# A change to a kernel

A Trainium2 kernel in raw Bass. Each change is traced through the code before it is run; then its result is given, and at the end why.

## The inputs

From the reference program:

~~~python
kernel_name = 'mk_decoder_preln_d1_seqx_r8_f1b4e3'
~~~

The reference program's inputs, by name, type and shape:

~~~text
x: float32 [32, 128, 128]
ctx_1024: float32 [32, 128, 128]
L0_attn_Wq: float32 [128, 128]
L0_attn_bq: float32 [128]
L0_attn_Wk: float32 [128, 128]
L0_attn_bk: float32 [128]
L0_attn_Wv: float32 [128, 128]
L0_attn_bv: float32 [128]
L0_attn_Wo: float32 [128, 128]
L0_attn_bo: float32 [128]
L0_xattn_Wq: float32 [128, 128]
L0_xattn_bq: float32 [128]
L0_xattn_Wk: float32 [128, 128]
L0_xattn_bk: float32 [128]
L0_xattn_Wv: float32 [128, 128]
L0_xattn_bv: float32 [128]
L0_ffn_centroids: float32 [8, 128]
L0_ffn_w1: float32 [8, 128, 512]
L0_ffn_b1: float32 [8, 512]
L0_ffn_w2: float32 [8, 512, 128]
L0_ffn_b2: float32 [8, 128]
L0_ffn_gamma: float32 [8, 128]
L0_ffn_beta: float32 [8, 128]
~~~

## The kernel

This version passes the check below. Parts that the changes do not touch are left out, as marked.

~~~python
import numpy as np
import concourse.bass as bass
from concourse import mybir
from contextlib import ExitStack
def preln_decoder_kernel(nc, T, out):
    F32 = mybir.dt.float32
    BF16 = mybir.dt.bfloat16
    I32 = mybir.dt.int32
    U32 = mybir.dt.uint32
    ALU = mybir.AluOpType
    ACT = mybir.ActivationFunctionType
    AX = mybir.AxisListType
    ds = bass.ds
    B, S, D = T["x"].shape
    E, _, F = T["w1"].shape
    H, HD = 16, 8
    G = 4
    NG = B // G
    GS = G * S
# ... lines 20 to 24 left out
    NTILE = B * S // 128 + E - 1
    NTC = NTILE + 1
# ... lines 27 to 29 left out
    SELF_SCALE = 1.0 / float(np.sqrt(D))
    HEAD_SCALE = 1.0 / float(np.sqrt(HD))
# ... lines 32 to 38 left out
    with ExitStack() as stack:
        def sb(name, shape, dt=F32):
            return stack.enter_context(nc.sbuf_tensor(name, shape, dt))
# ... lines 42 to 66 left out
        moments = [sb(f"moments_{i}", [128, G, 2]) for i in range(3)]
        var_eps = [sb(f"var_eps_{i}", [128, G]) for i in range(3)]
        rstd = [sb(f"rstd_{i}", [128, G]) for i in range(3)]
        centred = sb("centred", [128, GS])
# ... lines 71 to 98 left out
        x2 = sb("x2", [128, 2 * GS])
        feats = sb("feats", [128, GS])
        feats_t = sb("feats_t", [128, GS])
        var2 = sb("var2", [128, G])
        rstd2 = sb("rstd2", [128, G])
        pay = sb("pay", [128, G, PAY])
        aff = sb("aff", [128, B, E])
        aff_max = sb("aff_max", [128, G])
        aff_exp = sb("aff_exp", [128, G])
# ... lines 108 to 113 stand in the diff
        all_ones = sb("all_ones", [128, 128], BF16)
        tile_expert = sb("tile_expert", [128, NTC], I32)
        gather_idx = sb("gather_idx", [128, NTC], I32)
        scatter_idx = sb("scatter_idx", [128, NTC], I32)
        room = {"q": [q_stack[:, :].bitcast(F32), 0], "k": [k_stack[:, :].bitcast(F32), 0]}
        def carve(which, n, dt=F32):
            words = n if dt == F32 or dt == I32 else n // 2
            ap, at0 = room[which]
            room[which][1] = at0 + words
            assert at0 + words <= H * GS
            piece = ap[:, at0:at0 + words]
            return piece if dt == F32 else piece.bitcast(dt)
        ffn_row = [carve("q", PAY) for _ in range(RING)]
        ffn_row_t = [carve("k", D) for _ in range(2)]
        ffn_hid = [carve("q", F) for _ in range(2)]
        ffn_relu = [carve("q", F) for _ in range(2)]
        ffn_y = [carve("q", D) for _ in range(2)]
        ffn_out = [x_in[:, (E + n) * D:(E + n + 1) * D] for n in range(RING)]
        beta_cols = self_room[:, 0:E * 128]
# ... lines 133 to 138 stand in the diff
        s2_bank = ps("s2_bank", [128, 1024])
        pv_bank = ps("pv_bank", [128, 1024])
        self_bank = ps("self_bank", [128, 512])
        cross_bank = ps("cross_bank", [128, 512])
        hmax_bank = s1_bank[:, 512:576].bitcast(BF16)
        AFF = 896
        names = """x_loaded ctx_loaded qk_loaded vo_loaded cross_loaded ffn_loaded consts_made sel_made
            ln0_stats ln0_moments ln0_var ln0_rstd ln0_centred xn_ready
            ln1_stats ln1_moments ln1_var ln1_rstd ln1_centred xn2_ready
            ln2_stats ln2_moments ln2_var ln2_rstd ln2_centred feats_ready
            xn_transposed xn_t_ready q_done q_ready k_done k_ready v_done v_ready scores_done scores_ready
            topk_step neg_max_ready self_exp probs_ready inv_ready probs_n_ready probs_transposed probs_t_ready
            attn_done x_bo_ready x1_ready x1_bv_ready
            xn2_transposed xn2_t_ready xq_done xq_ready xq_rest_ready xq_part1 xq_split xq_stored xq_stacked
            ctx_transposed ctx_t_ready xk_done xk_ready xk_rest_ready xk_part1 xk_split xk_stored xk_stacked xv_done xv_ready ones_made
            s1_done s1_max hmax_step hmax_split hmax_transposed hmax_t_ready s2_done s2_exp pv_done
            wsum_inv_ready attended_ready x2_ready
# ... lines 156 to 162 stand in the diff
        s = {n: sem(n) for n in names}
        row_gathered = [sem(f"row_gathered_{r}") for r in range(RING)]
        row_scattered = [sem(f"row_scattered_{r}") for r in range(RING)]
        block = stack.enter_context(nc.Block())
        N_QK = 16 * 4
        N_VO = 16 * 4
        N_CROSS = 16 * 9
        N_FFN = 16 * (2 * E + 2)
        def wait_alone(eng, semaphore, n):
            eng.wait_ge(semaphore, n)
            if not isinstance(n, int):
                eng.nop(nofuse=True)
        def at(t, start, n, p=128):
            return t[0:p, ds(start, n)]
        def grouped(ap):
            return ap.rearrange("p (g n) -> p g n", g=G)
        def spread(ap, shape):
            return ap.to_broadcast(shape)
        def passes(eng, run):
            for g in range(-3, 2):
                run(g)
            with eng.Fori(2, NG - 4) as g:
                run(g)
            for g in range(NG - 4, NG + 1):
                run(g)
        def stages(g):
            if not isinstance(g, int):
                return True, True, True, True
# ... lines 191 to 196 stand in the diff
        eb = lambda ap: ap.rearrange("p (e b) -> p e b", b=B)
        chosen = carve("k", B * E)
        most = carve("k", B)
        counts = carve("k", 2 * E * B)
        running = carve("k", E * B)
        per_expert = carve("k", E)
        passed = carve("k", E * B)
        tiles_of = carve("k", E)
        tiles_end = carve("k", E)
        shift_of = carve("k", E)
        ones_f = carve("k", E * B)
        slot = carve("k", B)
# ... lines 209 to 215 stand in the diff
        expert_f = carve("k", NTC)
# ... lines 217 to 223 stand in the diff
                step[0] += 1
# ... lines 225 to 231 stand in the diff
            link(dve.tensor_tensor(be(chosen), aff[:, :, :], spread(most.rearrange("p (b a) -> p b a", a=1), [128, B, E]),
                                   ALU.is_equal))
            link(dve.tensor_scalar(per_expert, iota_f[:, 0:E], -1.0, float(E), ALU.mult, ALU.add))
            link(dve.tensor_tensor(be(chosen), be(chosen), spread(per_expert.rearrange("p (a e) -> p a e", a=1), [128, B, E]),
                                   ALU.mult))
            link(dve.tensor_reduce(most, be(chosen), AX.X, ALU.max))
            link(dve.tensor_tensor(onehot.rearrange("p (e b) -> p b e", b=B), be(chosen),
                                   spread(most.rearrange("p (b a) -> p b a", a=1), [128, B, E]), ALU.is_equal))
            dve.memset(ones_f, 1.0).then_inc(s["onehot_ready"], 1)
            dve.wait_ge(s["counts_done"], 1)
            link(dve.tensor_copy(counts, s1_bank[:, 0:2 * E * B]))
            total = counts[:, E * B:2 * E * B]
            dve.wait_ge(s["onehot_ready"], 1)
            link(dve.tensor_tensor_scan(running, ones_f, total, 0.0, ALU.mult, ALU.add))
            link(dve.tensor_reduce(per_expert, eb(total), AX.X, ALU.add))
            link(dve.tensor_scalar(chosen[:, 0:B], iota_f[:, 0:B], 128.0, None, ALU.mult))
            link(dve.tensor_tensor(eb(passed), spread(per_expert.rearrange("p (e a) -> p e a", a=1), [128, E, B]),
                                   spread(chosen[:, 0:B].rearrange("p (a b) -> p a b", a=1), [128, E, B]), ALU.is_gt))
            link(dve.tensor_reduce(tiles_of, eb(passed), AX.X, ALU.add))
            link(dve.tensor_tensor_scan(tiles_end, ones_f[:, 0:E], tiles_of, 0.0, ALU.mult, ALU.add))
            link(dve.tensor_tensor(shift_of, tiles_end, tiles_of, ALU.subtract))
            link(dve.scalar_tensor_tensor(shift_of, shift_of, 128.0, per_expert, ALU.mult, ALU.add))
            link(dve.tensor_tensor(shift_of, shift_of, eb(running)[:, :, B - 1], ALU.subtract))
            link(dve.tensor_tensor(running, running, total, ALU.subtract))
            link(dve.tensor_tensor(running, running, counts[:, 0:E * B], ALU.add))
            link(dve.tensor_tensor(eb(running), eb(running), spread(shift_of.rearrange("p (e a) -> p e a", a=1), [128, E, B]),
                                   ALU.add))
# ... lines 259 to 296 stand in the diff
                step(t // RING, t % RING)
            with eng.Fori(1, NTILE // RING) as i:
                for r in range(RING):
                    step(i, r)
            for t in range(NTILE // RING * RING, last):
                step(t // RING, t % RING)
        def tile(i, r, ahead):
            t = RING * i + r + ahead
            return t, (r + ahead) % RING, not isinstance(i, int) or 0 <= t < NTILE
        def expert_of(eng, t):
            col = tile_expert[0:1, t:t + 1] if isinstance(t, int) else tile_expert[0:1, ds(t, 1)]
# ... lines 308 to 320 stand in the diff
            pe.wait_ge(s["experts_ready"], 1)
            pe.wait_ge(s["b1_ready"], E)
            pe.wait_ge(s["w1_scaled"], E)
            def step(i, r):
                t, k, there = tile(i, r, 1)
                if there:
# ... lines 327 to 330 left out
                    pe.transpose(cross_bank[:, 0:128], ffn_row[k][:, 0:D], ident[:, :]).then_inc(s["row_transposed"], 1)
# ... lines 332 to 342 left out
                if there:
# ... lines 344 to 348 left out
                    for c in range(FC):
                        m = pe.matmul(bank[:, 0:D], ffn_relu[k % 2][:, c * 128:(c + 1) * 128],
                                      at(w2, e * (FC * D) + c * D, D), start=c == 0, stop=c == FC - 1)
                    m.then_inc(s["y_done"], 1)
            tiles(pe, step, -1, NTILE + 1)
        def ffn_vector(dve):
            def step(i, r):
                t, k, there = tile(i, r, 1)
                if there:
# ... lines 358 to 362 left out
                    dve.tensor_tensor(by_chunk(ffn_hid[k % 2]), by_chunk(s1_bank[:, (k % 2) * F:(k % 2 + 1) * F]),
                                      spread(at(b1_cols, e * FC, FC).rearrange("p (c a) -> p c a", a=1), [128, FC, 128]),
                                      ALU.add).then_inc(s["hid_ready"], 1)
                t, k, there = tile(i, r, 0)
                if there:
# ... lines 368 to 370 left out
                    dve.tensor_tensor(ffn_y[k % 2], bank[:, 0:D], at(b2_rows, e * D, D), ALU.add).then_inc(s["y_biased"], 1)
# ... lines 372 to 375 left out
                    dve.scalar_tensor_tensor(ffn_out[k], ffn_y[k % 2], ffn_row[k][:, 2 * D:2 * D + 1], ffn_row[k][:, D:2 * D],
                                             ALU.mult, ALU.add).then_inc(s["result_ready"], 1)
            tiles(dve, step, -1, NTILE)
        def ffn_scalar(act):
            def step(i, r):
                t, k, there = tile(i, r, 1)
                if there:
# ... lines 383 to 385 left out
                    act.activation(ffn_row_t[k % 2], cross_bank[:, 0:128], ACT.Copy).then_inc(s["row_t_ready"], 1)
                t, k, there = tile(i, r, 2)
                if there:
                    e = expert_of(act, t)
                    if not isinstance(i, int) or t >= 2:
                        act.wait_ge(s["hid_done"], t - 1)
                    act.activation(ffn_w1[k % 2], at(w1, e * F, F), ACT.Copy).then_inc(s["w1_picked"], 1)
                t, k, there = tile(i, r, 0)
                if there:
                    act.wait_ge(s["hid_ready"], t + 1)
# ... lines 396 to 410 stand in the diff
                    pool.indirect_dma_start(out=ffn_row[k], out_offset=None, in_=rows,
                                            in_offset=bass.IndirectOffsetOnAxis(ap=gather_idx[:, t:t + 1].bitcast(U32), axis=0))\
                        .then_inc(row_gathered[k], 16)
                if old >= 0:
                    pool.indirect_dma_start(out=out_rows,
                                            out_offset=bass.IndirectOffsetOnAxis(ap=scatter_idx[:, old:old + 1].bitcast(U32), axis=0),
# ... lines 417 to 422 left out
        def _(sp):
            def load_x(g):
                sp.dma_start(grouped(at(x_in, (g % 4) * GS, GS)),
# ... lines 426 to 440 left out
            def store(g, name, parts, scratch, reads):
                for a in range(NPART):
# ... lines 443 to 446 left out
                    sp.dma_start(scratch[:, a, :, :], parts[:, a, :]).then_inc(s[name + "_stored"], 16)
            def stack_parts(g, name, scratch, stacked, pieces):
# ... lines 449 to 453 left out
                for row, a, n in pieces:
                    src = scratch[:, a:a + n, :, :].rearrange("h c d t -> (c d) h t")
                    dst = stacked[row * HD:(row + n) * HD, ds(half(g) * H * GS, H * GS)]
                    sp.dma_start(dst.rearrange("p (h t) -> p h t", h=H), src).then_inc(s[name + "_stacked"], 16)
            def load_biases():
                wait_alone(sp, s["attn_done"], NG)
                wait_alone(sp, s["x_bo_ready"], NG)
                sp.dma_start(b1_cols[:, :], T["b1_t"]).then_inc(s["ffn_loaded"], 16)
                sp.dma_start(b2_rows, T["b2"].rearrange("e d -> (e d)").partition_broadcast(128)).then_inc(s["ffn_loaded"], 16)
            def run(g):
                has_f, has_c, has_e, has_s = stages(g)
                if isinstance(g, int) and g + 5 < NG:
# ... lines 466 to 469 left out
                if not isinstance(g, int) or 0 <= g + 1 < NG:
                    stack_parts(g + 1, "xk", k_scratch, k_stack, K_PIECES)
                    stack_parts(g + 1, "xq", q_scratch, q_stack, Q_PIECES)
                if not isinstance(g, int) or 0 < g + 3 < NG:
# ... lines 474 to 478 left out
                if isinstance(g, int) and g == NG - 3:
                    load_biases()
                if has_f:
                    wait_alone(sp, s["pay_ready"], g)
# ... lines 483 to 487 left out
            def load_ffn():
                for e in range(E):
                    sp.dma_start(at(w1, e * F, F), T["w1"][e, :, :]).then_inc(s["ffn_loaded"], 16)
                    sp.dma_start(at(w2, e * FC * D, FC * D).rearrange("p (c d) -> p c d", c=FC),
                                 T["w2"][e, :, :].rearrange("(c p) d -> p c d", c=FC)).then_inc(s["ffn_loaded"], 16)
            for g in range(-3, NG - 5):
# ... lines 494 to 496 left out
            with sp.Fori(NG - 5, NG - 3) as g:
                run(g)
            for g in range(NG - 3, NG):
                run(g)
            run(NG)
        def norm_stats(dve, n, src, base, g, ready, count):
# ... lines 503 to 505 left out
            for b in range(G):
                dve.bn_stats(stats[n][:, b, :], at(src, base + b * S, S)).then_inc(s[f"ln{n}_stats"], 1)
        def norm_moments(dve, n, g):
            for b in range(G):
                wait_alone(dve, s[f"ln{n}_stats"], G * g + b + 1)
                dve.bn_aggr(moments[n][:, b, :], stats[n][:, b, :]).then_inc(s[f"ln{n}_moments"], 1)
            dve.wait_ge(s[f"ln{n}_moments"], G * g + G)
            dve.tensor_scalar(var_eps[n][:, :], moments[n][:, :, 1], EPS, None, ALU.add).then_inc(s[f"ln{n}_var"], 1)
        def norm_rstd(pool, n, g):
            wait_alone(pool, s[f"ln{n}_var"], g + 1)
            pool.tensor_tensor(rstd[n][:, :], var_eps[n][:, :], minus_half[:, :], ALU.pow).then_inc(s[f"ln{n}_rstd"], 1)
        def norm_apply(pool, n, g, src, centred_buf, dst, done):
            shape = [128, G, S]
            pool.tensor_tensor(grouped(centred_buf), grouped(src), spread(moments[n][:, :, 0:1], shape),
                               ALU.subtract).then_inc(s[f"ln{n}_centred"], 1)
            wait_alone(pool, s[f"ln{n}_centred"], g + 1)
            wait_alone(pool, s[f"ln{n}_rstd"], g + 1)
            pool.tensor_tensor(grouped(dst), grouped(centred_buf),
                               spread(rstd[n][:, :].rearrange("p (g a) -> p g a", a=1), shape),
                               ALU.mult).then_inc(s[done], 1)
        @block.gpsimd
        def _(pool):
# ... lines 528 to 534 left out
            def later_constants():
                pool.memset(head_sel[:, :, :], 0.0).then_inc(s["consts_made"], 1)
                pool.memset(xv[:, :], 1.0).then_inc(s["ones_made"], 1)
                pool.memset(hmax_parts[:, :], 0.0).then_inc(s["ones_made"], 1)
                pool.memset(earlier[:, :], 1.0).then_inc(s["consts_made"], 1)
                pool.memset(all_ones[:, :], 1.0).then_inc(s["consts_made"], 1)
                pool.iota(iota_i[:, :], pattern=[[1, 128]], base=0, channel_multiplier=0).then_inc(s["consts_made"], 1)
                pool.iota(place_i[:, :], pattern=[[0, 1]], base=1, channel_multiplier=1).then_inc(s["consts_made"], 1)
                wait_alone(pool, s["consts_made"], 10)
# ... lines 544 to 549 stand in the diff
                    if i > 0:
                        wait_alone(pool, s["sel_made"], i)
                    pool.affine_select(out=head_sel[:, :, :], in_=head_sel[:, :, :], compare_op=ALU.not_equal, fill=1.0,
                                       base=-H * i, pattern=[[-1, H], [0, 128]], channel_multiplier=1)\
                        .then_inc(s["sel_made"], 1)
            def split_rest(g, name, full, rest, parts):
                wait_alone(pool, s[name + "_ready"], 2 * g + 2)
                if name == "xq":
                    wait_alone(pool, s["xk_split"], g + 1)
                elif later(g, 1):
                    wait_alone(pool, s["xq_split"], g)
                pool.tensor_tensor(rest[:, :], full[:, :], parts[:, 0, :], ALU.subtract).then_inc(s[name + "_rest_ready"], 1)
            def split_last(g, name, rest, parts):
                wait_alone(pool, s[name + "_part1"], g + 1)
                pool.tensor_tensor(parts[:, 2, :], rest[:, :], parts[:, 1, :], ALU.subtract).then_inc(s[name + "_split"], 1)
            def add_attended(g, j):
                n = G * g + j
                wait_alone(pool, s["attended_ready"], n + 1)
                pool.tensor_tensor(at(x2, half(g) * GS + j * S, S), at(x1_bv, (g % 4) * GS + j * S, S),
                                   attended[:, (j % 2) * S:(j % 2 + 1) * S], ALU.add).then_inc(s["x2_ready"], 1)
            def first_norm(h):
# ... lines 571 to 575 left out
                norm_apply(pool, 0, h, at(x_in, (h % 4) * GS, GS), centred[:, :], xn[:, :], "xn_ready")
            def scale_w1(e):
                wait_alone(pool, s["b1_done"], e + 1)
                pool.tensor_scalar(w1[:, e * F:(e + 1) * F], w1[:, e * F:(e + 1) * F], gamma_t[:, e:e + 1], 1.0,
                                   ALU.mult, ALU.mult).then_inc(s["w1_scaled"], 1)
            def run(g):
                has_f, has_c, has_e, has_s = stages(g)
                f, e, h = g - 1, g + 2, g + 3
                if isinstance(g, int) and g == NG - 1:
# ... lines 585 to 589 left out
                if has_f:
                    add_attended(f, 3)
                if not isinstance(g, int) or 0 <= e - 1 < NG:
                    split_last(e - 1, "xq", rest, xq_parts)
                if has_e:
                    if later(e, 1):
                        wait_alone(pool, s["x1_ready"], e)
                    pool.tensor_tensor(grouped(x_bo[:, :]), grouped(at(x_in, (e % 4) * GS, GS)),
                                       spread(bo_rows[:, :].rearrange("p (a n) -> p a n", a=1), [128, G, S]),
                                       ALU.add).then_inc(s["x_bo_ready"], 1)
                    split_rest(e, "xk", xk, rest, xk_parts)
                if has_c:
                    if later(g, 2):
                        wait_alone(pool, s["pay_ready"], g - 1)
                    add_attended(g, 0)
                if has_e:
                    split_last(e, "xk", rest, xk_parts)
                if has_f:
# ... lines 608 to 624 stand in the diff
                    wait_alone(pool, s["rstd2_step"], 3 * f + 2)
                    pool.tensor_scalar(var2[:, :], rstd2[:, :], 1.0, EPS, ALU.mult, ALU.add).then_inc(s["rstd2_step"], 1)
                    wait_alone(pool, s["rstd2_step"], 3 * f + 3)
# ... lines 628 to 634 stand in the diff
                    add_attended(g, 2)
                if isinstance(g, int) and g == NG - 1:
                    for expert in range(E // 2, E):
                        scale_w1(expert)
                if has_e:
                    pool.tensor_tensor(grouped(at(x1_bv, (e % 4) * GS, GS)), grouped(x1[:, :]),
                                       spread(xbv_rows[:, :].rearrange("p (a n) -> p a n", a=1), [128, G, S]),
                                       ALU.add).then_inc(s["x1_bv_ready"], 1)
                if has_f:
                    wait_alone(pool, s["rstd2_ready"], f + 1)
                    pool.tensor_tensor(pay[:, :, 0:D], grouped(feats[:, :]),
                                       spread(rstd2[:, :].rearrange("p (g a) -> p g a", a=1), [128, G, S]),
                                       ALU.mult).then_inc(s["pay_ready"], 1)
                if not isinstance(g, int) or h + 1 < NG:
# ... lines 649 to 660 left out
        def _(dve):
# ... lines 662 to 665 left out
            def topk(g, r):
                for b in range(G):
# ... lines 668 to 670 left out
                    elif r > 0:
                        wait_alone(dve, s["topk_step"], 32 * g + 8 * (r - 1) + 4 + b + 1)
                    dve.max(best8[:, b, r, :], at(src, b * S, S)).then_inc(s["topk_step"], 1)
                for b in range(G):
                    src = scores if r == 0 else left
                    wait_alone(dve, s["topk_step"], 32 * g + 8 * r + b + 1)
                    dve.match_replace(at(left, b * S, S), best8[:, b, r, :], at(src, b * S, S), TAKEN)\
# ... lines 678 to 684 left out
            def hmax_split(g, j):
# ... lines 686 to 689 left out
                parts = [hmax_parts[:, i * 128 + a * H:i * 128 + (a + 1) * H] for a in range(2)]
                maxima = neg_hmax[:, i * H:(i + 1) * H]
                dve.tensor_copy(parts[0], maxima).then_inc(s["hmax_step"], 1)
                dve.wait_ge(s["hmax_step"], n + 1)
                dve.tensor_tensor(parts[1], maxima, parts[0], ALU.subtract).then_inc(s["hmax_split"], 1)
            def normalise(g, j):
# ... lines 696 to 702 left out
                dve.tensor_tensor(attended[:, i * S:(i + 1) * S].rearrange("p (h d) -> p h d", d=HD), pv[:, :, 0:HD],
                                  spread(wsum_inv[:, :].rearrange("p (h a) -> p h a", a=1), [128, H, HD]),
                                  ALU.mult).then_inc(s["attended_ready"], 1)
            def next_maxima(g, j, u):
                g2, j2 = (g, j + 1) if j + 1 < G else (g + 1, 0)
                if isinstance(g2, int) and not 0 <= g2 < NG:
# ... lines 709 to 713 left out
            def expert_bias(g, n):
                if isinstance(g, int) and NG - 2 <= g < NG:
                    expert = (g - (NG - 2)) * (E // 2) + n
# ... lines 717 to 720 left out
                    dve.tensor_tensor(place, self_bank[:, 0:F].rearrange("p (c n) -> p c n", c=FC)[:, :, 0], place, ALU.add).then_inc(s["b1_ready"], 1)
            def run(g):
                has_f, has_c, has_e, has_s = stages(g)
                f, e, h = g - 1, g + 2, g + 3
                if isinstance(g, int) and g == NG - 2:
                    dve.wait_ge(s["attn_done"], NG)
                    dve.tensor_copy(beta_cols.rearrange("p (e n) -> p e n", e=E),
                                    spread(beta_t[:, :].rearrange("p (e a) -> p e a", a=1), [128, E, 128]))\
                       .then_inc(s["beta_made"], 1)
                if not isinstance(g, int) or h + 1 < NG:
                    first_norm(h + 1)
                if isinstance(g, int) and g == -3:
                    dve.wait_ge(s["vo_loaded"], N_VO)
                    dve.tensor_copy(bv_cols[:, :], spread(bv_col[:, 0:1], [128, 128])).then_inc(s["bv_made"], 1)
                    dve.wait_ge(s["wvo_done"], 1)
                    dve.tensor_copy(wvo_t[:, :], cross_bank[:, 0:D]).then_inc(s["wvo_ready"], 1)
                    dve.tensor_copy(bvo_rows[:, :], cross_bank[:, D:2 * D]).then_inc(s["wvo_ready"], 1)
# ... lines 738 to 740 left out
                if has_f:
                    normalise(f, 3)
                if has_e:
# ... lines 744 to 746 left out
                    dve.tensor_scalar(neg_max[:, :], best8[:, :, 0, 0], -SELF_SCALE, None, ALU.mult)\
# ... lines 748 to 752 left out
                if has_e:
# ... lines 754 to 756 left out
                    for b in range(G):
                        dve.wait_ge(s["self_exp"], G * e + b + 1)
                        dve.scalar_tensor_tensor(at(probs, b * S, S), at(left, b * S, S), TAKEN, at(expd, b * S, S),
                                                 ALU.is_equal, ALU.mult, accum_out=prob_sum[:, b:b + 1])\
# ... lines 761 to 766 left out
                    for b in range(G):
                        dve.tensor_scalar(at(probs_n, b * S, S), at(probs, b * S, S), prob_inv[:, b:b + 1], 0.0,
                                          ALU.mult, ALU.max).then_inc(s["probs_n_ready"], 1)
                expert_bias(g, 0)
                if has_c:
                    normalise(g, 0)
                    next_maxima(g, 1, 0)
                if has_f:
                    norm_stats(dve, 2, x2, half(f) * GS, f, "x2_ready", G * g)
# ... lines 776 to 781 stand in the diff
                    dve.wait_ge(s["attn_done"], e + 1)
                    dve.wait_ge(s["x_bo_ready"], e + 1)
                    if later(e, 1):
                        dve.wait_ge(s["x1_bv_ready"], e)
                    dve.tensor_tensor(x1[:, :], cross_bank[:, :], x_bo[:, :], ALU.add).then_inc(s["x1_ready"], 1)
                    norm_stats(dve, 1, x1, 0, e, "x1_ready", e + 1)
# ... lines 788 to 796 left out
                if has_s:
# ... lines 798 to 801 left out
                    dve.tensor_tensor(grouped(at(v, half(h) * GS, GS)), grouped(self_bank[:, :]),
                                      spread(bvo_rows[:, :].rearrange("p (a n) -> p a n", a=1), [128, G, S]),
                                      ALU.add).then_inc(s["v_ready"], 1)
                if has_f:
# ... lines 806 to 816 left out
                if has_f:
# ... lines 818 to 827 left out
                if has_f:
                    dve.wait_ge(s["aff_exp_ready"], g)
                    dve.tensor_scalar(aff_den[:, :], aff_exp[:, :], 1.0, None, ALU.add).then_inc(s["aff_den_ready"], 1)
                expert_bias(g, 3)
                if has_f:
# ... lines 833 to 839 left out
        def _(act):
# ... lines 841 to 847 left out
            def evacuate(dst, bank, done, count, ready, bias=None):
                act.wait_ge(s[done], count)
                if bias is None:
                    act.activation(dst, bank, ACT.Copy).then_inc(s[ready], 1)
                else:
                    act.activation(dst, bank, ACT.Identity, bias=bias_cols[:, bias:bias + 1]).then_inc(s[ready], 1)
            def exps(g, j, u):
# ... lines 855 to 858 left out
                act.activation(weights[:, u, :], s2_bank[:, (u % 2) * GS:(u % 2 + 1) * GS], ACT.Exp,
                               scale=HEAD_SCALE).then_inc(s["s2_exp"], 1)
# ... lines 861 to 865 left out
            def part0(g, name, parts, bias):
                act.activation(parts[:, 0, :], cross_bank[:, :], ACT.Identity, bias=bias_cols[:, bias:bias + 1])\
                   .then_inc(s[name + "_ready"], 1)
            def part1(g, name, rest, parts):
                act.wait_ge(s[name + "_rest_ready"], g + 1)
                act.activation(parts[:, 1, :], rest[:, :], ACT.Copy).then_inc(s[name + "_part1"], 1)
            def run(g):
                has_f, has_c, has_e, has_s = stages(g)
                e, h = g + 2, g + 3
                def step(n, before, after):
# ... lines 876 to 879 left out
                    after()
                    g2, j2 = (g, n // 2 + 1) if n // 2 + 1 < G else (g + 1, 0)
                    if n % 2 == 1 and has_c and not (isinstance(g2, int) and not 0 <= g2 < NG):
                        hmax_out(g2, j2)
                def context():
# ... lines 885 to 887 left out
                    if has_e:
                        evacuate(ctx_t[:, :], cross_bank[:, :], "ctx_transposed", e + 1, "ctx_t_ready")
                def keys_and_weights():
                    if not isinstance(g, int) or 0 <= e - 1 < NG:
                        part1(e - 1, "xq", rest, xq_parts)
                    if has_e:
# ... lines 894 to 896 left out
                        evacuate(xk[:, :], cross_bank[:, :], "xk_done", e + 1, "xk_ready", 3)
# ... lines 898 to 901 left out
                        for b in range(G):
                            act.activation(at(expd, b * S, S), at(scores, b * S, S), ACT.Exp, bias=neg_max[:, b:b + 1],
                                           scale=SELF_SCALE).then_inc(s["self_exp"], 1)
                def values():
                    if has_e:
# ... lines 907 to 909 left out
                        act.activation(at(xv, (e % 4) * G * H * HC, G * H * HC)
                                       .rearrange("p (n c) -> p n c", c=HC)[:, :, 0:HD],
                                       cross_bank[:, :].rearrange("p (n c) -> p n c", c=HD), ACT.Copy)\
# ... lines 913 to 919 left out
                def probs_out():
                    if has_e:
                        evacuate(probs_t[:, :], cross_bank[:, :], "probs_transposed", e + 1, "probs_t_ready")
# ... lines 923 to 931 left out
                def feats_out():
                    if has_f:
                        evacuate(feats_t[:, :], cross_bank[:, :], "feats_transposed", g, "feats_t_ready")
                def xn2_out():
                    if has_e:
                        evacuate(xn2_t[:, :], cross_bank[:, :], "xn2_transposed", e + 1, "xn2_t_ready")
                def cross_queries():
                    if has_e:
# ... lines 940 to 942 left out
                        evacuate(xq[:, :], cross_bank[:, :], "xq_done", e + 1, "xq_ready", 2)
                        part0(e, "xq", xq_parts, 2)
                def affinity_exp():
                    if has_f:
# ... lines 947 to 949 left out
                        act.activation(aff_exp[:, :], aff_max[:, :], ACT.Exp, scale=-1.0).then_inc(s["aff_exp_ready"], 1)
# ... lines 951 to 965 left out
        def _(pe):
            def transposed(src, bank, g, ready, count, done):
                pe.wait_ge(s[ready], count)
                for b in range(G):
                    m = pe.transpose(bank[:, b * S:(b + 1) * S], src(b), ident[:, :])
                m.then_inc(s[done], 1)
# ... lines 972 to 974 left out
            def stack_at(g, j, h):
                return half(g) * H * GS + h * GS + j * S
            def s1(g, j, u):
# ... lines 978 to 985 left out
                for i in range(4):
                    o = stack_at(g, j, 4 * u + i)
                    m = pe.matmul(s1_bank[:, (u % 2) * GS + i * S:(u % 2) * GS + (i + 1) * S], at(q_stack, o, S),
                                  at(k_stack, o, S), start=True, stop=True)
                m.then_inc(s["s1_done"], 1)
            def s2(g, j, u):
# ... lines 992 to 996 left out
                for i in range(4):
                    o = stack_at(g, j, 4 * u + i)
                    to = s2_bank[:, (u % 2) * GS + i * S:(u % 2) * GS + (i + 1) * S]
                    pe.matmul(to, at(k_stack, o, S), at(q_stack, o, S), start=True, stop=False)
# ... lines 1001 to 1008 left out
            def pv(g, j, u):
# ... lines 1010 to 1017 left out
                for i in range(4):
                    h = u * 4 + i
                    m = pe.matmul(pv_bank[:, (j % 2) * 512 + h * HC:(j % 2) * 512 + (h + 1) * HC],
                                  weights[:, u, i * S:(i + 1) * S],
                                  at(xv, (g % 4) * G * H * HC + (j * H + h) * HC, HC), start=True, stop=True)
                m.then_inc(s["pv_done"], 1)
            def run(g):
                has_f, has_c, has_e, has_s = stages(g)
                e, h, f = g + 2, g + 3, g - 1
                def step(n, before, after):
# ... lines 1028 to 1030 left out
                    ahead = not isinstance(g2, int) or 0 <= g2 < NG
                    if has_c and u == 0:
                        s2(g, j, u)
                        s2(g, j, u + 1)
                    if ahead and has_c:
                        for w in (u, u + 1):
                            s1(g2, j2, w)
# ... lines 1038 to 1046 stand in the diff
                        pv(g, j, u + 1)
                def context():
                    if isinstance(g, int) and g == -2:
                        pe.wait_ge(s["cross_loaded"], N_CROSS)
                        pe.wait_ge(s["wvo_ready"], 2)
                    if has_e:
                        pe.wait_ge(s["ctx_loaded"], 16 * (e + 1))
                        if later(e, 1):
                            pe.wait_ge(s["xq_ready"], 2 * e)
                        transposed(lambda b: ctx_in[:, b * S:(b + 1) * S], cross_bank, e, "consts_made", 10,
                                   "ctx_transposed")
                def cross_keys():
                    if has_e:
                        project(cross_bank, xwk_t, ctx_t, "ctx_t_ready", e + 1, "xk_done")
                def cross_values():
                    if has_e:
                        pe.wait_ge(s["xk_ready"], 2 * e + 2)
                        for b in range(G):
                            m = pe.matmul(cross_bank[:, b * D:(b + 1) * D], ctx_t[:, b * S:(b + 1) * S], xwv_t[:, :],
# ... lines 1066 to 1075 left out
                def probs_rows():
                    if has_e:
                        pe.wait_ge(s["xv_ready"], e + 1)
                        transposed(lambda b: probs_n[:, b * S:(b + 1) * S], cross_bank, e, "probs_n_ready", G * e + G,
                                   "probs_transposed")
                def attention():
                    if has_e:
                        pe.wait_ge(s["probs_t_ready"], e + 1)
                        pe.wait_ge(s["v_ready"], e + 1)
                        for b in range(G):
                            m = pe.matmul(cross_bank[:, b * D:(b + 1) * D], probs_t[:, b * S:(b + 1) * S],
                                          at(v, half(e) * GS + b * D, D), start=True, stop=True)
# ... lines 1088 to 1095 left out
                        for b in range(G):
                            m = pe.matmul(self_bank[:, b * S:(b + 1) * S], q_t[:, b * S:(b + 1) * S],
                                          k_t[:, b * S:(b + 1) * S], start=True, stop=True)
                        m.then_inc(s["scores_done"], 1)
                def feats_rows():
                    if has_f:
                        if has_e:
# ... lines 1103 to 1109 stand in the diff
                        pe.wait_ge(s["scores_ready"], h + 1)
                        if isinstance(h, int) and h == 0:
                            pe.wait_ge(s["wvo_ready"], 2)
                        for b in range(G):
                            m = pe.matmul(self_bank[:, b * D:(b + 1) * D], xn_t[:, b * S:(b + 1) * S], wvo_t[:, :],
                                          start=True, stop=True)
                        m.then_inc(s["v_done"], 1)
                def affinities():
                    if has_f:
# ... lines 1119 to 1125 left out
                def xn2_rows():
                    if has_e:
                        pe.wait_ge(s["x1_ready"], e + 1)
                        if has_f:
                            pe.wait_ge(s["feats_t_ready"], f + 1)
                        transposed(lambda b: xn2[:, b * S:(b + 1) * S], cross_bank, e, "xn2_ready", e + 1,
                                   "xn2_transposed")
                def cross_queries():
                    if has_e:
                        project(cross_bank, xwq_t, xn2_t, "xn2_t_ready", e + 1, "xq_done")
                def expert_bias(n):
                    if isinstance(g, int) and NG - 2 <= g < NG:
                        expert = (g - (NG - 2)) * (E // 2) + n
# ... lines 1139 to 1152 left out
                if isinstance(g, int) and g == -3:
                    pe.wait_ge(s["vo_loaded"], N_VO)
                    pe.matmul(cross_bank[:, 0:D], wv[:, :], wo_t[:, :], start=True, stop=True)
                    pe.wait_ge(s["bv_made"], 1)
                    pe.matmul(cross_bank[:, D:2 * D], bv_cols[:, :], wo_t[:, :], start=True, stop=True)\
# ... lines 1158 to 1201 left out
~~~

## The check

Each version is built for the chip and then run in the instruction-level simulator with its race detector on. The run must end, and the outputs must be finite and agree with the reference within bounds. A version can fail by a data race, a semaphore race, a deadlock, NaN or inf, wrong values, a read of memory that it has not written, or a refusal by the build. The simulator fills memory that was never written with NaN and refuses most reads of bytes that still belong to an earlier tile.

## Change 1, to the kernel above

~~~diff
--- before.py
+++ after.py
@@ -108,6 +108,7 @@
         aff_den = sb("aff_den", [128, G])
         iota_i = sb("iota_i", [128, 128], I32)
         iota_f = sb("iota_f", [128, 128])
+        iota_bf = sb("iota_bf", [128, 128], BF16)
         place_i = sb("place_i", [128, 1], I32)
         place_f = sb("place_f", [128, 1])
         earlier = sb("earlier", [128, 128], BF16)
@@ -133,6 +134,7 @@
         ffn_w1 = [self_room[:, E * 128 + n * F:E * 128 + (n + 1) * F] for n in range(2)]
         b2_rows = x_in[:, 0:E * D]
         lo_hot = carve("k", B * 128, BF16)
+        apart = self_room[:, 8 * GS:8 * GS + 8 * 128]
         hi_hot = carve("k", B * 2 * NTC, BF16)
         onehot = carve("k", E * B, BF16)
         s1_bank = ps("s1_bank", [128, 1024])
@@ -156,7 +158,7 @@
             feats_transposed feats_t_ready aff_done aff_ready aff_max_ready aff_exp_ready aff_den_ready alpha_ready
             rstd2_step rstd2_ready base_ready pay_ready pay_stored bv_made xk_zeroed xq_zeroed wvo_done wvo_ready
             beta_made b1_done b1_ready w1_scaled iota_made
-            route_step onehot_ready counts_done slots_ready tok_done tok_ready experts_ready
+            route_step onehot_ready counts_done slots_ready lo_ready apart_ready lo_hot_made tok_done tok_ready experts_ready
             row_transposed row_t_ready hid_done hid_ready w1_picked relu_ready
             y_done y_biased result_ready
             """.split()
@@ -191,6 +193,10 @@
             return 0 <= g - 1, 0 <= g < NG, 0 <= g + 2 < NG, g + 3 < NG
         def half(g):
             return g % 2
+        def last_group(g):
+            return isinstance(g, int) and g == NG - 1
+        def feats_count(f):
+            return f + G if last_group(f) else f + 1
         def later(g, first):
             return not isinstance(g, int) or g >= first
         be = lambda ap: ap.rearrange("p (b e) -> p b e", e=E)
@@ -209,7 +215,8 @@
         slot_i = carve("k", B, I32)
         hi_i = carve("k", B, I32)
         lo_i = carve("k", B, I32)
-        hi_f = carve("k", B)
+        hi_bf = carve("k", B, BF16)
+        neg_lo = carve("k", B)
         lo_f = carve("k", B)
         hi_eq = carve("k", B * NTC, BF16)
         after = carve("k", NTC * E)
@@ -217,7 +224,10 @@
         token_f = carve("k", NTC)
         empty_f = carve("k", NTC)
         index_f = carve("k", NTC)
-        LO_CHUNK = 8
+        ACT_CHUNK = 8
+        DVE_LO = B - ACT_CHUNK
+        col = lambda ap: ap.rearrange("p (b a) -> p b a", a=1)
+        row = lambda ap: ap.rearrange("p (a n) -> p a n", a=1)
         def route_vector(dve):
             step = [0]
             def link(ins):
@@ -225,7 +235,7 @@
                 ins.then_inc(s["route_step"], 1)
                 dve.wait_ge(s["route_step"], step[0])
             dve.wait_ge(s["aff_ready"], NG)
-            dve.wait_ge(s["iota_made"], 4)
+            dve.wait_ge(s["iota_made"], 5)
             dve.wait_ge(s["attended_ready"], B)
             dve.wait_ge(s["s2_done"], 4 * B)
             link(dve.tensor_reduce(most, aff[:, :, :], AX.X, ALU.max))
@@ -259,38 +269,34 @@
             link(dve.tensor_tensor(running, running, onehot, ALU.mult))
             link(dve.tensor_reduce(slot, running.rearrange("p (e b) -> p b e", b=B), AX.X, ALU.add))
             link(dve.tensor_copy(slot_i, slot))
+            link(dve.tensor_scalar(lo_i, slot_i, 127, None, ALU.bitwise_and))
+            dve.tensor_scalar(neg_lo, lo_i, -1.0, None, ALU.mult).then_inc(s["lo_ready"], 1)
+            dve.tensor_copy(lo_f, lo_i).then_inc(s["lo_ready"], 1)
             link(dve.tensor_scalar(hi_i, slot_i, 7, None, ALU.logical_shift_right))
-            link(dve.tensor_scalar(lo_i, slot_i, 127, None, ALU.bitwise_and))
-            link(dve.tensor_copy(hi_f, hi_i))
-            link(dve.tensor_copy(lo_f, lo_i))
-            col = lambda ap: ap.rearrange("p (b a) -> p b a", a=1)
-            row = lambda ap: ap.rearrange("p (a n) -> p a n", a=1)
-            link(dve.tensor_tensor(hi_eq.rearrange("p (b n) -> p b n", b=B), spread(row(iota_f[:, 0:NTC]), [128, B, NTC]),
-                                   spread(col(hi_f), [128, B, NTC]), ALU.is_equal))
+            link(dve.tensor_copy(hi_bf, hi_i))
+            link(dve.tensor_tensor(hi_eq.rearrange("p (b n) -> p b n", b=B), spread(row(iota_bf[:, 0:NTC]), [128, B, NTC]),
+                                   spread(col(hi_bf), [128, B, NTC]), ALU.is_equal))
             parts = hi_hot.rearrange("p (b k n) -> p b k n", b=B, k=2)
             heq = hi_eq.rearrange("p (b n) -> p b n", b=B)
             dve.tensor_scalar(parts[:, :, 0, :], heq, place_f[:, 0:1], None, ALU.mult).then_inc(s["slots_ready"], 1)
-            dve.tensor_tensor(parts[:, :, 1, :], heq, spread(col(iota_f[:, 0:B]), [128, B, NTC]), ALU.mult)\
+            dve.tensor_tensor(parts[:, :, 1, :], heq, spread(col(iota_bf[:, 0:B]), [128, B, NTC]), ALU.mult)\
                .then_inc(s["slots_ready"], 1)
-            for b in range(0, B, LO_CHUNK):
-                dve.tensor_tensor(lo_hot[:, b * 128:(b + LO_CHUNK) * 128].rearrange("p (b n) -> p b n", b=LO_CHUNK),
-                                  spread(row(iota_f[:, :]), [128, LO_CHUNK, 128]),
-                                  spread(col(lo_f[:, b:b + LO_CHUNK]), [128, LO_CHUNK, 128]),
+            dve.wait_ge(s["lo_ready"], 2)
+            for b in range(DVE_LO):
+                dve.tensor_scalar(lo_hot[:, b * 128:(b + 1) * 128], iota_bf[:, :], lo_f[:, b:b + 1], None,
                                   ALU.is_equal).then_inc(s["slots_ready"], 1)
+            dve.wait_ge(s["tok_done"], 1)
+            link(dve.tensor_copy(token_f, self_bank[:, 0:NTC]))
+            link(dve.tensor_scalar(index_f, self_bank[:, NTC:2 * NTC], float(S), -1.0, ALU.mult, ALU.add))
+            link(dve.tensor_tensor(index_f, token_f, index_f, ALU.add))
+            dve.tensor_scalar(gather_idx[:, :], index_f, 0.0, None, ALU.max).then_inc(s["tok_ready"], 1)
+            link(dve.tensor_scalar(empty_f, token_f, 0.5, float(2 * B * S), ALU.is_lt, ALU.mult))
+            dve.tensor_tensor(scatter_idx[:, :], empty_f, index_f, ALU.add).then_inc(s["tok_ready"], 1)
             link(dve.tensor_tensor(after.rearrange("p (t e) -> p t e", e=E), spread(col(iota_f[:, 0:NTC]), [128, NTC, E]),
                                    spread(row(tiles_end), [128, NTC, E]), ALU.is_ge))
             link(dve.tensor_reduce(expert_f, after.rearrange("p (t e) -> p t e", e=E), AX.X, ALU.add))
             link(dve.tensor_scalar(expert_f, expert_f, float(E - 1), None, ALU.min))
             dve.tensor_copy(tile_expert[:, :], expert_f).then_inc(s["experts_ready"], 1)
-            dve.wait_ge(s["tok_done"], 1)
-            link(dve.tensor_copy(token_f, self_bank[:, 0:NTC]))
-            link(dve.tensor_scalar(empty_f, token_f, 0.5, float(2 * B * S), ALU.is_lt, ALU.mult))
-            link(dve.tensor_scalar(index_f, self_bank[:, NTC:2 * NTC], float(S), -1.0, ALU.mult, ALU.add))
-            link(dve.tensor_tensor(token_f, token_f, index_f, ALU.add))
-            link(dve.tensor_scalar(index_f, token_f, 0.0, None, ALU.max))
-            dve.tensor_copy(gather_idx[:, :], index_f).then_inc(s["tok_ready"], 1)
-            link(dve.tensor_tensor(empty_f, empty_f, token_f, ALU.add))
-            dve.tensor_copy(scatter_idx[:, :], empty_f).then_inc(s["tok_ready"], 1)
             ffn_vector(dve)
         def tiles(eng, step, first, last):
             for t in range(first, RING):
@@ -308,13 +314,15 @@
             return eng.value_load(col, min_val=0, max_val=E - 1)
         def ffn_tensor(pe):
             pe.wait_ge(s["onehot_ready"], 1)
-            pe.wait_ge(s["iota_made"], 4)
+            pe.wait_ge(s["iota_made"], 5)
             pe.matmul(s1_bank[:, 0:E * B], earlier[:, :], onehot, start=True, stop=True)
             pe.matmul(s1_bank[:, E * B:2 * E * B], all_ones[:, :], onehot, start=True, stop=True)\
               .then_inc(s["counts_done"], 1)
             for b in range(B):
-                if b % LO_CHUNK == 0:
-                    pe.wait_ge(s["slots_ready"], 3 + b // LO_CHUNK)
+                if b < DVE_LO:
+                    pe.wait_ge(s["slots_ready"], 3 + b)
+                elif (b - DVE_LO) % ACT_CHUNK == 0:
+                    pe.wait_ge(s["lo_hot_made"], 1 + (b - DVE_LO) // ACT_CHUNK)
                 m = pe.matmul(self_bank[:, 0:2 * NTC], lo_hot[:, b * 128:(b + 1) * 128],
                               hi_hot[:, b * 2 * NTC:(b + 1) * 2 * NTC], start=b == 0, stop=b == B - 1)
             m.then_inc(s["tok_done"], 1)
@@ -396,15 +404,25 @@
                     if not isinstance(i, int) or t >= 2:
                         act.wait_ge(s["y_done"], t - 1)
                     act.activation(ffn_relu[k % 2], ffn_hid[k % 2], ACT.Relu).then_inc(s["relu_ready"], 1)
+            act.wait_ge(s["lo_ready"], 1)
+            for b in range(DVE_LO, B):
+                act.activation(apart[:, (b % 8) * 128:(b % 8 + 1) * 128], iota_f[:, :], ACT.Square,
+                               bias=neg_lo[:, b:b + 1]).then_inc(s["apart_ready"], 1)
+                if (b + 1) % ACT_CHUNK == 0:
+                    act.wait_ge(s["apart_ready"], b + 1 - DVE_LO)
+                    act.activation(lo_hot[:, (b + 1 - ACT_CHUNK) * 128:(b + 1) * 128], apart[:, 0:ACT_CHUNK * 128], ACT.Relu,
+                                   bias=1.0, scale=-1.0).then_inc(s["lo_hot_made"], 1)
             act.wait_ge(s["experts_ready"], 1)
             act.wait_ge(s["w1_scaled"], E)
             tiles(act, step, -2, NTILE)
         def ffn_pool(pool):
             wait_alone(pool, s["s2_done"], 4 * B)
-            wait_alone(pool, s["tok_ready"], 2)
             wait_alone(pool, s["pay_stored"], 16 * NG)
+            wait_alone(pool, s["tok_ready"], 1)
             for t in range(NTILE + RING):
                 k, old = t % RING, t - RING
+                if old == 0:
+                    wait_alone(pool, s["tok_ready"], 2)
                 if old >= 0:
                     pool.wait_ge(s["result_ready"], old + 1)
                 if t < NTILE:
@@ -544,6 +562,7 @@
                 pool.affine_select(out=earlier[:, :], in_=earlier[:, :], compare_op=ALU.is_gt, fill=0.0, base=0,
                                    pattern=[[1, 128]], channel_multiplier=-1).then_inc(s["iota_made"], 1)
                 pool.tensor_copy(iota_f[:, :], iota_i[:, :]).then_inc(s["iota_made"], 1)
+                pool.tensor_copy(iota_bf[:, :], iota_i[:, :]).then_inc(s["iota_made"], 1)
                 pool.tensor_copy(place_f[:, :], place_i[:, :]).then_inc(s["iota_made"], 1)
                 pool.memset(pay[:, :, 2 * D:PAY], 0.0).then_inc(s["iota_made"], 1)
                 for i in range(2):
@@ -608,17 +627,19 @@
                     norm_rstd(pool, 2, f)
                     if later(f, 1):
                         wait_alone(pool, s["feats_transposed"], f)
-                    norm_apply(pool, 2, f, at(x2, half(f) * GS, GS), centred[:, :], feats[:, :], "feats_ready")
+                    if not last_group(f):
+                        norm_apply(pool, 2, f, at(x2, half(f) * GS, GS), centred[:, :], feats[:, :], "feats_ready")
                 if has_e:
                     norm_rstd(pool, 1, e)
                     if later(e, 1):
                         wait_alone(pool, s["xn2_transposed"], e)
                     if has_f:
-                        wait_alone(pool, s["feats_ready"], f + 1)
+                        wait_alone(pool, s["feats_ready"], feats_count(f))
                     norm_apply(pool, 1, e, x1[:, :], centred[:, :], xn2[:, :], "xn2_ready")
                 if has_c:
                     add_attended(g, 1)
                 if has_f:
+                    wait_alone(pool, s["ln2_rstd"], f + 1)
                     pool.tensor_tensor(var2[:, :], rstd[2][:, :], rstd[2][:, :], ALU.mult).then_inc(s["rstd2_step"], 1)
                     wait_alone(pool, s["rstd2_step"], 3 * f + 1)
                     pool.tensor_tensor(rstd2[:, :], var2[:, :], moments[2][:, :, 1], ALU.mult).then_inc(s["rstd2_step"], 1)
@@ -628,7 +649,7 @@
                     pool.tensor_tensor(rstd2[:, :], var2[:, :], minus_half[:, :], ALU.pow).then_inc(s["rstd2_ready"], 1)
                     if later(f, 1):
                         wait_alone(pool, s["pay_stored"], 16 * f)
-                    wait_alone(pool, s["feats_ready"], f + 1)
+                    wait_alone(pool, s["feats_ready"], feats_count(f))
                     pool.tensor_tensor(pay[:, :, D:2 * D], grouped(at(x2, half(f) * GS, GS)), grouped(feats[:, :]),
                                        ALU.add).then_inc(s["base_ready"], 1)
                 if has_c:
@@ -776,6 +797,14 @@
                     if later(f, 1):
                         dve.wait_ge(s["rstd2_ready"], f)
                     norm_moments(dve, 2, f)
+                if has_f and last_group(f):
+                    dve.wait_ge(s["feats_transposed"], f)
+                    dve.wait_ge(s["base_ready"], f)
+                    dve.wait_ge(s["pay_ready"], f)
+                    dve.wait_ge(s["ln2_rstd"], f + 1)
+                    for b in range(G):
+                        dve.tensor_scalar(at(feats, b * S, S), at(x2, half(f) * GS + b * S, S), moments[2][:, b, 0:1],
+                                          rstd[2][:, b:b + 1], ALU.subtract, ALU.mult).then_inc(s["feats_ready"], 1)
                 if has_c:
                     next_maxima(g, 1, 2)
                 if has_e:
@@ -1038,9 +1067,9 @@
                     if has_c and u == 2:
                         s2(g, j, u)
                         s2(g, j, u + 1)
+                    after()
                     if has_c:
                         pv(g, j, u)
-                    after()
                     if ahead and u == 2 and has_c:
                         hmax_rows(g2, j2)
                     if has_c:
@@ -1103,7 +1132,7 @@
                             pe.wait_ge(s["x1_ready"], e + 1)
                         if isinstance(g, int) and g == NG - 1:
                             pe.wait_ge(s["xq_ready"], 2 * NG)
-                        transposed(lambda b: feats[:, b * S:(b + 1) * S], cross_bank, f, "feats_ready", f + 1,
+                        transposed(lambda b: feats[:, b * S:(b + 1) * S], cross_bank, f, "feats_ready", feats_count(f),
                                    "feats_transposed")
                 def self_values():
                     if has_s:
~~~

### Trace

1. The diff, in order:
   - `iota_bf` is added: [128,128] BF16, 256 bytes per partition.
   - `apart = self_room[:, 8*GS:8*GS+1024]` is added.
   - Three semaphores are added: `lo_ready`, `apart_ready`, `lo_hot_made`.
   - `last_group` and `feats_count` are added.
   - The `hi_f` carve becomes `hi_bf`, and `neg_lo` is carved.
   - `col`/`row` move outward, and `iota_made` is awaited at 5.
   - The routing chain is reordered. `lo_hot` is built per column on Vector and in one chunk of 8 on Scalar. The token indices are now computed before `tile_expert`.
   - The PE waits for `lo_hot` change, and Pool waits `tok_ready` at 1, then at 2.
   - The last group's `feats` moves from Pool to Vector.
   - PE's `after()` moves ahead of `pv(g, j, u)`.

2. Sizes. The input shapes and `G = 4` give S=D=128, G=4, GS=512. `expert_bias(g, 3)` with `E // 2` gives E=8. The k room holds 8192 words. B=64 gives NTC=72, and `lo_hot` 4096 plus `hi_hot` 4608 would already exceed it. B=32 fits: NG=8, NTC=40, `lo_hot` 2048 words, `hi_hot` 1280, `hi_eq` 640, `counts` 512, `after` 320, the rest about 1700. The growth is 16 words for the narrower `hi_bf` and the new `neg_lo`, so the carve assert holds. The names total about 130, below the 256 on the core, of which some are reserved.

3. Constants. Increments of `iota_made` are `affine_select`, `iota_f`, `iota_bf`, `place_f` and the `pay` memset, which makes 5. Vector and PE both await 5, so `iota_bf` has its bytes. Values 0..127 are exact in BF16, and so are slot high parts up to 39.

4. Low part. `lo_i` is closed by `link`. `neg_lo` raises `lo_ready` to 1 and `lo_f` raises it to 2. Can Scalar's wait at 1 be met by the wrong one? Both are Vector instructions in one strict FIFO, which the Trainium skill's PSUM page states for that queue, so 1 means `neg_lo`. Vector waits for 2 before it reads `lo_f`. The `hi_i`, `hi_bf` and `hi_eq` steps are each linked.

5. Scalar chunk: ACT_CHUNK=8, DVE_LO=24. b=24 writes `apart[:, 0:128]`, b=28 writes 512:640, b=31 writes 896:1024. At b=31, `(b+1)%8==0` and the wait is `apart_ready` 8, equal to eight increments. The Relu then writes `lo_hot[:, 3072:4096]`. Only one chunk exists, so no slot of `apart` is reused. Square(iota - lo) is 0 on a match and at least 1 elsewhere, and Relu(1 - x) gives 1 or 0. Bias as a [128,1] pointer or an immediate is a legal form by the Trainium skill's ScalarE page. Scalar's read of `iota_f` is ordered through Vector's wait on `iota_made`, then `lo_ready`.

6. Does anything still use `k_stack` or that part of `self_room`? Vector passes `s2_done` 4*B and `attended_ready` B before `lo_ready`, so attention reads of the stacks are over. `beta_cols` ends at 1024 and `ffn_w1` at 1024+2F, at most 2048 because two F fit in `s1_bank`. `apart` starts at 4096. The other views of `self_room` are in left-out lines; the printed ones do not overlap it.

7. PE accumulation. b=0 waits `slots_ready` 3: two increments for `hi_hot` and one for column 0. b=12 waits 15, b=23 waits 26, the total of 2+24. b=24 waits `lo_hot_made` 1, and b=25..31 follow it. Every column is covered, in one group with start at b=0.

8. Indices. `index_f` becomes S*b-1, then token is added with a link. `gather_idx` is its max with 0. `token_f` stays intact for `empty_f`, and `scatter_idx` is `empty_f` plus `index_f`, the same arithmetic as before. `tok_ready` 1 means gather and 2 means scatter, in Vector order. Pool gathers t=0..RING-1 after 1, and at `old == 0` it waits 2 before the first scatter. `ffn_row` in the q room is protected by `s2_done`. `experts_ready` now comes after the reads of `self_bank`, so PE's expert phase still starts behind them.

9. Last norm. In pass g=8, f=7. Pool added 7 increments of `feats_ready` for f=0..6, Vector adds 4, total 11, and `feats_count(7)` is 11. f inside the loop is not an int and gets f+1. Could Vector's increments meet a wait for 7? Vector first waits `base_ready` 7, which follows Pool's seventh increment, so they cannot.

10. Vector's overwrite of `feats`: `feats_transposed` 7, `base_ready` 7 and `pay_ready` 7 cover the PE read and both Pool reads of group 6. `ln2_rstd` 8 covers rstd, and `norm_moments` waited for all `ln2_moments`. `x2` was awaited by `norm_stats`. Both pointer scalars are fp32, and subtract then mult gives the norm.

11. Is there a cycle? Vector emits `ln2_var` 8 before those waits. Pool's `norm_rstd` needs only that, then awaits `feats_transposed` 7 from the previous group. `pay_ready` 7 is at the end of Pool's pass 7. Pool then computes `rstd2`, with the new `ln2_rstd` wait replacing the one skipped with `norm_apply`, and awaits 11. PE's transpose awaits 11 too. Nothing loops back.

12. PE reorder. At each step PE has issued both `s2` calls before `after()`, so Scalar's exps can proceed. Could `after()` wait on something needing `pv(g, j, u)`? `normalise` reads all 16 heads, so it needs `pv(g, j, u+1)` as well, which already stood behind `after()`. A dependence through `attended_ready` would have been a cycle before too. The only finer consumer is the reuse of `weights[:, u, :]`, by a later j. Does `after()` lose an ordering from pv's waits? `cross_keys`, `cross_values`, `probs_rows`, `attention`, `xn2_rows` and `self_values` each carry their own wait on the previous evacuation. The assignment of functions to steps is left out.

13. Forecast. No printed line yields a fault. The riskiest new access is Scalar's write to `apart` inside `self_room`; `act.wait_ge(s["lo_ready"], 1)`, behind Vector's `attended_ready` B, orders it after attention. The next is Vector's `feats` write, closed by its four waits. The version is expected to pass, with some doubt left by the hidden views and step schedule.

Verdict before the run: it passes the check (chance of passing: 80 in 100).

### Result

The version failed with a data race.

~~~text
RaceCondition: Single-core race (core 0)
READ(tile_expert) without proper synchronization with prior op WRITE(tile_expert) which is DVE instruction #938, but this READ is only synchronized with DVE instructions through #937.
Prior Instruction I-3231 : DVE TensorCopy wait:S[route_step]>=33 out=[dt.int32@tile_expert_set:[[40, 128], [1, 40]]] in=[dt.float32@k_stack_set+6480:[[8192, 128], [1, 40]]]  update:S[experts_ready]++1
Current Instruction I-3233 : DVE TensorLoad out=[R[DVE_tmp_load_tile_expert_3232]] in=[dt.int32@tile_expert_set:[[40, 1], [1, 1]]] 
~~~

## Why change 1 failed

Another version passed the same check. Against the failing version:

~~~diff
--- before.py
+++ after.py
@@ -297,6 +297,7 @@
             link(dve.tensor_reduce(expert_f, after.rearrange("p (t e) -> p t e", e=E), AX.X, ALU.add))
             link(dve.tensor_scalar(expert_f, expert_f, float(E - 1), None, ALU.min))
             dve.tensor_copy(tile_expert[:, :], expert_f).then_inc(s["experts_ready"], 1)
+            dve.wait_ge(s["experts_ready"], 1)
             ffn_vector(dve)
         def tiles(eng, step, first, last):
             for t in range(first, RING):
~~~

The routing chain now ends with `dve.tensor_copy(tile_expert[:, :], expert_f).then_inc(s["experts_ready"], 1)`, and `ffn_vector(dve)` follows at once. Its `expert_of` issues `value_load` on `tile_expert`: the TensorLoad I-3233.

The last wait on Vector is that of the `link` before the copy. Counting `link` calls gives 33, the message's `route_step>=33`. It proves the clamp of `expert_f` (#937) complete, but says nothing of the copy (#938). PE and Scalar wait for `experts_ready`; Vector does not.

In the passing kernel the same copy stood before `dve.wait_ge(s["tok_done"], 1)` and the token links. Those waited for later Vector instructions, so the checker, which counts Vector progress in order, had passed the copy before the load. The change moved the token block ahead and took that cover away.

The rule comes from the message, and the Trainium skill's VectorE page agrees: without a semaphore, a same-engine read after a write can be stale, as measured between Vector ops. Its PSUM page adds that the sequencer waits only for dispatch. A register load right behind the copy could read, on a chip, what `tile_expert` held before the copy, and so pick wrong `b1_cols`; not run. The added `dve.wait_ge(s["experts_ready"], 1)` waits for the copy's completion, so it cures the fault.

The trace in hindsight. Step 8 went wrong. It says "`experts_ready` now comes after the reads of `self_bank`, so PE's expert phase still starts behind them", and so checks the move only for another engine. Vector's own read of `tile_expert` was never listed, and its order behind the copy was taken for granted. The printed code points to it: `expert_of` reads `tile_expert`, `ffn_vector(dve)` is the next call and indexes `b1_cols` by `e`, and its first trip starts at tile 0. The neighbours of the moved block were the place to look: the old text had six `link` waits after the copy, the new text none.

Step 2's sizes hold: B=32, NTC=40, and `expert_f` at word 6480, as the message prints. Its "rest about 1700" should be 1840, for a total of 6640 of 8192 words; harmless. Step 13 placed its doubt in hidden views and the step schedule, while the fault lay in printed lines.

To carry over. When a reorder makes a write the last instruction before the same engine reads those bytes, check that a wait on that write's own completion remains, since waits in the block moved away may have been its only cover.
